# Reordering the tensor engine's per-unit work in the layer-0 attention loop, with the two score matmuls issued separately

A Trainium2 kernel in raw Bass, reviewed for correctness before it was run.

## The reference

~~~python
import numpy as np
import jax
import jax.numpy as jnp
def _softmax(x, axis=-1):
    return jax.nn.softmax(x, axis=axis)
def _gelu(x):
    return jax.nn.gelu(x, approximate=True)
def _silu(x):
    return jax.nn.silu(x)
def _sigmoid(x):
    return jax.nn.sigmoid(x)
def _layernorm(x, axis=-1, eps=1e-05):
    m = jnp.mean(x, axis=axis, keepdims=True)
    v = jnp.var(x, axis=axis, keepdims=True)
    return (x - m) / jnp.sqrt(v + eps)
def _scatter_add(tgt, idx, src, axis=0):
    return tgt.at[idx].add(src)
def _segment_sum(src, seg, n):
    return jax.ops.segment_sum(src, seg, n)
kernel_name = 'mk_seq_preln_d2_jaxref_r8_6e454f'
def setup_inputs(seed: int=0):
    np.random.seed(seed)
    _w = jnp.asarray
    def _L0_attn_setup():
        import jax, jax.numpy as jnp
        import numpy as np
        D_MODEL = 128
        NUM_HEADS = 16
        HEAD_DIM = D_MODEL // NUM_HEADS
        D_FF = 512
        EPS = 1e-05
        def layer_norm(x, gamma, beta):
            mu = jnp.mean(x, axis=-1, keepdims=True)
            var = jnp.mean((x - mu) ** 2, axis=-1, keepdims=True)
            return (x - mu) * jax.lax.rsqrt(var + EPS) * gamma + beta
        def apply_rope(t):
            S, d = (t.shape[-2], t.shape[-1])
            inv_freq = 1.0 / 10000.0 ** (jnp.arange(0, d, 2, dtype=jnp.float32) / d)
            angles = jnp.arange(S, dtype=jnp.float32)[:, None] * inv_freq[None, :]
            sin, cos = (jnp.sin(angles), jnp.cos(angles))
            tp = t.reshape(*t.shape[:-1], d // 2, 2)
            t0, t1 = (tp[..., 0], tp[..., 1])
            rot = jnp.stack([t0 * cos - t1 * sin, t0 * sin + t1 * cos], axis=-1)
            return rot.reshape(t.shape)
        key = jax.random.key(seed)
        ks = jax.random.split(key, 18)
        s = 0.02
        d, f = (D_MODEL, D_FF)
        return {'x': jax.random.normal(ks[0], (2, 256, d), dtype=jnp.float32), 'Wq': jax.random.normal(ks[1], (d, d), dtype=jnp.float32) * s, 'bq': jnp.zeros((d,), jnp.float32), 'Wk': jax.random.normal(ks[2], (d, d), dtype=jnp.float32) * s, 'bk': jnp.zeros((d,), jnp.float32), 'Wv': jax.random.normal(ks[3], (d, d), dtype=jnp.float32) * s, 'bv': jnp.zeros((d,), jnp.float32), 'Wo': jax.random.normal(ks[4], (d, d), dtype=jnp.float32) * s, 'bo': jnp.zeros((d,), jnp.float32), 'W1': jax.random.normal(ks[5], (d, f), dtype=jnp.float32) * s, 'b1': jnp.zeros((f,), jnp.float32), 'W2': jax.random.normal(ks[6], (f, d), dtype=jnp.float32) * s, 'b2': jnp.zeros((d,), jnp.float32), 'g1': jnp.ones((d,), jnp.float32), 'beta1': jnp.zeros((d,), jnp.float32), 'g2': jnp.ones((d,), jnp.float32), 'beta2': jnp.zeros((d,), jnp.float32)}
    _L0_attn_in = _L0_attn_setup()
    def _L0_ffn_setup():
        import jax, jax.numpy as jnp
        import numpy as np
        D_MODEL = 128
        D_HIDDEN = 512
        NUM_BANKS = 16
        NUM_SELECTED = 2
        key = jax.random.key(seed)
        ks = jax.random.split(key, 7)
        s = 0.02
        return {'tensor': jax.random.normal(ks[0], (4, 128, D_MODEL), dtype=jnp.float32), 'Wr': jax.random.normal(ks[1], (D_MODEL, NUM_BANKS), dtype=jnp.float32) * s, 'br': jnp.zeros((NUM_BANKS,), dtype=jnp.float32), 'W1': jax.random.normal(ks[2], (NUM_BANKS, D_MODEL, D_HIDDEN), dtype=jnp.float32) * s, 'b1': jnp.zeros((NUM_BANKS, D_HIDDEN), dtype=jnp.float32), 'W2': jax.random.normal(ks[3], (NUM_BANKS, D_HIDDEN, D_MODEL), dtype=jnp.float32) * s, 'b2': jnp.zeros((NUM_BANKS, D_MODEL), dtype=jnp.float32)}
    _L0_ffn_in = _L0_ffn_setup()
    def _L1_attn_setup():
        import jax, jax.numpy as jnp
        import numpy as np
        _J6 = jnp.array([[0, 0, 0, 0, 0, 1], [0, 0, 0, 0, -1, 0], [0, 0, 0, 1, 0, 0], [0, 0, 1, 0, 0, 0], [0, -1, 0, 0, 0, 0], [1, 0, 0, 0, 0, 0]], dtype=jnp.float32)
        _PI = jnp.array([0, 0, 0, 1, 1, 2])
        _PJ = jnp.array([1, 2, 3, 2, 3, 3])
        def exterior(p1, p2):
            L = p1[..., _PI] * p2[..., _PJ] - p1[..., _PJ] * p2[..., _PI]
            n = jnp.clip(jnp.linalg.norm(L, axis=-1, keepdims=True), 1e-12)
            return L / n
        key = jax.random.key(seed)
        ks = jax.random.split(key, 8)
        B, T, D, H = (2, 256, 128, 16)
        pd = 4
        s = 0.02
        return {'x': jax.random.normal(ks[0], (B, T, D), jnp.float32), 'w_qkv': jax.random.normal(ks[1], (3 * D, D), jnp.float32) * s, 'b_qkv': jnp.zeros((3 * D,), jnp.float32), 'w1_write': jax.random.normal(ks[2], (pd * H, D), jnp.float32) * s, 'w2_write': jax.random.normal(ks[3], (pd * H, D), jnp.float32) * s, 'w1_read': jax.random.normal(ks[4], (pd * H, D), jnp.float32) * s, 'w2_read': jax.random.normal(ks[5], (pd * H, D), jnp.float32) * s, 'w_out': jax.random.normal(ks[6], (D, D), jnp.float32) * s, 'b_out': jnp.zeros((D,), jnp.float32), 'decay_logits': jnp.full((H,), 4.6, jnp.float32), 'bias_scale': jnp.full((H,), 0.1, jnp.float32)}
    _L1_attn_in = _L1_attn_setup()
    def _L1_ffn_setup():
        import jax, jax.numpy as jnp
        import numpy as np
        TOP_K = 2
        key = jax.random.key(seed)
        ks = jax.random.split(key, 6)
        B, T, H, E, F = (2, 256, 128, 8, 512)
        s = 0.02
        return {'hidden_states': jax.random.normal(ks[0], (B, T, H), dtype=jnp.float32), 'router_w': jax.random.normal(ks[1], (E, H), dtype=jnp.float32) * s, 'w1': jax.random.normal(ks[2], (E, F, H), dtype=jnp.float32) * s, 'b1': jax.random.normal(ks[3], (E, F), dtype=jnp.float32) * s, 'w2': jax.random.normal(ks[4], (E, H, F), dtype=jnp.float32) * s, 'b2': jax.random.normal(ks[5], (E, H), dtype=jnp.float32) * s}
    _L1_ffn_in = _L1_ffn_setup()
    _d = {'L0_attn_x': _L0_attn_in['x'], 'L0_attn_Wq': _L0_attn_in['Wq'], 'L0_attn_bq': _L0_attn_in['bq'], 'L0_attn_Wk': _L0_attn_in['Wk'], 'L0_attn_bk': _L0_attn_in['bk'], 'L0_attn_Wv': _L0_attn_in['Wv'], 'L0_attn_bv': _L0_attn_in['bv'], 'L0_attn_Wo': _L0_attn_in['Wo'], 'L0_attn_bo': _L0_attn_in['bo'], 'L0_attn_W1': _L0_attn_in['W1'], 'L0_attn_b1': _L0_attn_in['b1'], 'L0_attn_W2': _L0_attn_in['W2'], 'L0_attn_b2': _L0_attn_in['b2'], 'L0_attn_g1': _L0_attn_in['g1'], 'L0_attn_beta1': _L0_attn_in['beta1'], 'L0_attn_g2': _L0_attn_in['g2'], 'L0_attn_beta2': _L0_attn_in['beta2'], 'L0_ffn_Wr': _L0_ffn_in['Wr'], 'L0_ffn_br': _L0_ffn_in['br'], 'L0_ffn_W1': _L0_ffn_in['W1'], 'L0_ffn_b1': _L0_ffn_in['b1'], 'L0_ffn_W2': _L0_ffn_in['W2'], 'L0_ffn_b2': _L0_ffn_in['b2'], 'L1_attn_w_qkv': _L1_attn_in['w_qkv'], 'L1_attn_b_qkv': _L1_attn_in['b_qkv'], 'L1_attn_w1_write': _L1_attn_in['w1_write'], 'L1_attn_w2_write': _L1_attn_in['w2_write'], 'L1_attn_w1_read': _L1_attn_in['w1_read'], 'L1_attn_w2_read': _L1_attn_in['w2_read'], 'L1_attn_w_out': _L1_attn_in['w_out'], 'L1_attn_b_out': _L1_attn_in['b_out'], 'L1_attn_decay_logits': _L1_attn_in['decay_logits'], 'L1_attn_bias_scale': _L1_attn_in['bias_scale'], 'L1_ffn_router_w': _L1_ffn_in['router_w'], 'L1_ffn_w1': _L1_ffn_in['w1'], 'L1_ffn_b1': _L1_ffn_in['b1'], 'L1_ffn_w2': _L1_ffn_in['w2'], 'L1_ffn_b2': _L1_ffn_in['b2']}
    _x0 = _d['L0_attn_x']
    _d['L0_attn_x'] = jax.random.normal(jax.random.fold_in(jax.random.key(seed), 1), (8, 512, 128), dtype=_x0.dtype)
    del _x0
    return _d
def reference(L0_attn_x, L0_attn_Wq, L0_attn_bq, L0_attn_Wk, L0_attn_bk, L0_attn_Wv, L0_attn_bv, L0_attn_Wo, L0_attn_bo, L0_attn_W1, L0_attn_b1, L0_attn_W2, L0_attn_b2, L0_attn_g1, L0_attn_beta1, L0_attn_g2, L0_attn_beta2, L0_ffn_Wr, L0_ffn_br, L0_ffn_W1, L0_ffn_b1, L0_ffn_W2, L0_ffn_b2, L1_attn_w_qkv, L1_attn_b_qkv, L1_attn_w1_write, L1_attn_w2_write, L1_attn_w1_read, L1_attn_w2_read, L1_attn_w_out, L1_attn_b_out, L1_attn_decay_logits, L1_attn_bias_scale, L1_ffn_router_w, L1_ffn_w1, L1_ffn_b1, L1_ffn_w2, L1_ffn_b2):
    def _L0_attn_ref(x, Wq, bq, Wk, bk, Wv, bv, Wo, bo, W1, b1, W2, b2, g1, beta1, g2, beta2):
        import jax, jax.numpy as jnp
        import numpy as np
        D_MODEL = 128
        NUM_HEADS = 16
        HEAD_DIM = D_MODEL // NUM_HEADS
        D_FF = 512
        EPS = 1e-05
        def layer_norm(x, gamma, beta):
            mu = jnp.mean(x, axis=-1, keepdims=True)
            var = jnp.mean((x - mu) ** 2, axis=-1, keepdims=True)
            return (x - mu) * jax.lax.rsqrt(var + EPS) * gamma + beta
        def apply_rope(t):
            S, d = (t.shape[-2], t.shape[-1])
            inv_freq = 1.0 / 10000.0 ** (jnp.arange(0, d, 2, dtype=jnp.float32) / d)
            angles = jnp.arange(S, dtype=jnp.float32)[:, None] * inv_freq[None, :]
            sin, cos = (jnp.sin(angles), jnp.cos(angles))
            tp = t.reshape(*t.shape[:-1], d // 2, 2)
            t0, t1 = (tp[..., 0], tp[..., 1])
            rot = jnp.stack([t0 * cos - t1 * sin, t0 * sin + t1 * cos], axis=-1)
            return rot.reshape(t.shape)
        B, S, d = x.shape
        H, hd = (NUM_HEADS, HEAD_DIM)
        x_norm = layer_norm(x, g1, beta1)
        q = (x_norm @ Wq + bq).reshape(B, S, H, hd).transpose(0, 2, 1, 3)
        k = (x_norm @ Wk + bk).reshape(B, S, H, hd).transpose(0, 2, 1, 3)
        v = (x_norm @ Wv + bv).reshape(B, S, H, hd).transpose(0, 2, 1, 3)
        q = apply_rope(q)
        k = apply_rope(k)
        q = q * (1.0 / jnp.sqrt(jnp.float32(hd)))
        scores = jnp.einsum('bhqd,bhkd->bhqk', q, k)
        attn = jax.nn.softmax(scores, axis=-1)
        out = jnp.einsum('bhqk,bhkd->bhqd', attn, v)
        out = out.transpose(0, 2, 1, 3).reshape(B, S, d)
        attn_out = out @ Wo + bo
        x = x + attn_out
        x_norm2 = layer_norm(x, g2, beta2)
        ffn = jax.nn.relu(x_norm2 @ W1 + b1) @ W2 + b2
        return x + ffn
    def _L0_ffn_ref(tensor, Wr, br, W1, b1, W2, b2):
        import jax, jax.numpy as jnp
        import numpy as np
        D_MODEL = 128
        D_HIDDEN = 512
        NUM_BANKS = 16
        NUM_SELECTED = 2
        logits = jnp.einsum('bsd,de->bse', tensor, Wr) + br
        probs = jax.nn.softmax(logits, axis=-1)
        topv, topi = jax.lax.top_k(probs, NUM_SELECTED)
        gate = jnp.sum(jax.nn.one_hot(topi, NUM_BANKS, dtype=tensor.dtype) * topv[..., None], axis=-2)
        h = jax.nn.relu(jnp.einsum('bsd,edh->bseh', tensor, W1) + b1)
        y = jnp.einsum('bseh,ehm->bsem', h, W2) + b2
        out = jnp.einsum('bse,bsem->bsm', gate, y)
        return out
    def _L1_attn_ref(x, w_qkv, b_qkv, w1_write, w2_write, w1_read, w2_read, w_out, b_out, decay_logits, bias_scale):
        import jax, jax.numpy as jnp
        import numpy as np
        _J6 = jnp.array([[0, 0, 0, 0, 0, 1], [0, 0, 0, 0, -1, 0], [0, 0, 0, 1, 0, 0], [0, 0, 1, 0, 0, 0], [0, -1, 0, 0, 0, 0], [1, 0, 0, 0, 0, 0]], dtype=jnp.float32)
        _PI = jnp.array([0, 0, 0, 1, 1, 2])
        _PJ = jnp.array([1, 2, 3, 2, 3, 3])
        def exterior(p1, p2):
            L = p1[..., _PI] * p2[..., _PJ] - p1[..., _PJ] * p2[..., _PI]
            n = jnp.clip(jnp.linalg.norm(L, axis=-1, keepdims=True), 1e-12)
            return L / n
        B, T, D = x.shape
        H = decay_logits.shape[0]
        dh = D // H
        pd = w1_write.shape[0] // H
        scale = dh ** (-0.5)
        qkv = (x @ w_qkv.T + b_qkv).reshape(B, T, 3, H, dh)
        qkv = jnp.transpose(qkv, (2, 0, 3, 1, 4))
        q, k, v = (qkv[0], qkv[1], qkv[2])
        std_logits = jnp.einsum('bhqd,bhkd->bhqk', q, k) * scale
        x_prev = jnp.concatenate([jnp.zeros((B, 1, D), x.dtype), x[:, :-1]], axis=1)
        w1 = (x_prev @ w1_write.T).reshape(B, T, H, pd)
        w2 = (x @ w2_write.T).reshape(B, T, H, pd)
        write_lines = exterior(w1, w2)
        r1 = (x @ w1_read.T).reshape(B, T, H, pd)
        r2 = (x @ w2_read.T).reshape(B, T, H, pd)
        read_lines = exterior(r1, r2)
        J_write = jnp.einsum('bthi,ij->bthj', write_lines, _J6)
        incidence = jnp.einsum('bqhp,bkhp->bhqk', read_lines, J_write)
        decays = jax.nn.sigmoid(decay_logits)
        pos = jnp.arange(T, dtype=x.dtype)
        diffs = pos[:, None] - pos[None, :]
        past = diffs > 0
        diffs_pos = jnp.where(past, diffs, 0.0)
        weights = decays[:, None, None] ** diffs_pos[None] * past[None].astype(x.dtype)
        bias = incidence * weights[None] * bias_scale[None, :, None, None]
        logits = std_logits + bias
        causal_mask = diffs < 0
        logits = jnp.where(causal_mask[None, None], -jnp.inf, logits)
        attn = jax.nn.softmax(logits, axis=-1)
        out = jnp.einsum('bhqk,bhkd->bqhd', attn, v).reshape(B, T, D)
        return out @ w_out.T + b_out
    def _L1_ffn_ref(hidden_states, router_w, w1, b1, w2, b2):
        import jax, jax.numpy as jnp
        import numpy as np
        TOP_K = 2
        x = hidden_states
        router_logits = jnp.einsum('bth,eh->bte', x, router_w)
        topk_values, topk_indices = jax.lax.top_k(router_logits, TOP_K)
        topk_weights = jax.nn.softmax(topk_values.astype(jnp.float32), axis=-1).astype(x.dtype)
        h1 = jnp.einsum('bth,efh->btef', x, w1) + b1
        h1 = jax.nn.gelu(h1, approximate=False)
        expert_outputs = jnp.einsum('btef,ehf->bteh', h1, w2) + b2
        gather_idx = topk_indices[..., None]
        topk_expert_outputs = jnp.take_along_axis(expert_outputs, gather_idx, axis=2)
        mixed_output = jnp.sum(topk_expert_outputs * topk_weights[..., None], axis=2)
        return mixed_output
    x = L0_attn_x
    x = x + _L0_attn_ref(_layernorm(x, axis=-1), L0_attn_Wq, L0_attn_bq, L0_attn_Wk, L0_attn_bk, L0_attn_Wv, L0_attn_bv, L0_attn_Wo, L0_attn_bo, L0_attn_W1, L0_attn_b1, L0_attn_W2, L0_attn_b2, L0_attn_g1, L0_attn_beta1, L0_attn_g2, L0_attn_beta2)
    x = x + _L0_ffn_ref(_layernorm(x, axis=-1), L0_ffn_Wr, L0_ffn_br, L0_ffn_W1, L0_ffn_b1, L0_ffn_W2, L0_ffn_b2)
    x = x + _L1_attn_ref(_layernorm(x, axis=-1), L1_attn_w_qkv, L1_attn_b_qkv, L1_attn_w1_write, L1_attn_w2_write, L1_attn_w1_read, L1_attn_w2_read, L1_attn_w_out, L1_attn_b_out, L1_attn_decay_logits, L1_attn_bias_scale)
    x = x + _L1_ffn_ref(_layernorm(x, axis=-1), L1_ffn_router_w, L1_ffn_w1, L1_ffn_b1, L1_ffn_w2, L1_ffn_b2)
    return x
_drawn_inputs = setup_inputs
def setup_inputs(seed=0):
    import zlib
    import numpy as np
    out = dict(_drawn_inputs(seed))
    spreads = {'L0_attn_bq': (0.0, 0.8),
     'L0_attn_bk': (0.0, 0.8),
     'L0_attn_bv': (0.0, 0.729),
     'L0_attn_bo': (0.0, 0.1),
     'L0_attn_b1': (0.0, 0.517),
     'L0_attn_b2': (0.0, 0.1),
     'L0_attn_g1': (1.0, 0.6),
     'L0_attn_beta1': (0.0, 0.8),
     'L0_attn_g2': (1.0, 0.6),
     'L0_attn_beta2': (0.0, 0.8),
     'L0_ffn_br': (0.0, 0.8),
     'L0_ffn_b1': (0.0, 0.8),
     'L0_ffn_b2': (0.0, 0.8),
     'L1_attn_b_qkv': (0.0, 0.731),
     'L1_attn_b_out': (0.0, 0.375),
     'L1_attn_decay_logits': (4.599999904632568, 0.6),
     'L1_attn_bias_scale': (0.10000000149011612, 0.6)}
    factors = {'L0_attn_Wq': 8.0,
     'L0_attn_Wk': 8.0,
     'L0_attn_Wv': 8.0,
     'L0_attn_Wo': 5.591,
     'L0_ffn_Wr': 7.529,
     'L0_ffn_W1': 8.0,
     'L0_ffn_W2': 8.0,
     'L1_attn_w_qkv': 8.0,
     'L1_attn_w1_write': 64.0,
     'L1_attn_w2_write': 64.0,
     'L1_attn_w1_read': 64.0,
     'L1_attn_w2_read': 64.0,
     'L1_attn_w_out': 4.554,
     'L1_ffn_router_w': 3.199,
     'L1_ffn_w1': 3.039,
     'L1_ffn_b1': 23.017,
     'L1_ffn_w2': 2.984,
     'L1_ffn_b2': 7.796}
    for name, (base, spread) in spreads.items():
        noise = np.random.default_rng([zlib.crc32(name.encode()), seed]).standard_normal(out[name].shape)
        drawn = base * np.exp(spread * noise) if base else spread * noise
        out[name] = jnp.asarray(drawn.astype(out[name].dtype))
    for name, factor in factors.items():
        out[name] = (out[name] * factor).astype(out[name].dtype)
    return out
~~~

## The kernel before

This version passed the check below.

Parts that the change does not touch are left out, as marked.

~~~python
from contextlib import ExitStack
import numpy as np
import concourse.bass as bass
from concourse import mybir
F32 = mybir.dt.float32
BF16 = mybir.dt.bfloat16
I32 = mybir.dt.int32
ALU = mybir.AluOpType
ACT = mybir.ActivationFunctionType
AX_X = mybir.AxisListType.X
P = 128
D = 128
B, S = 8, 512
T = S // P
H = 16
HD = D // H
QUAD = 4
F = 512
FC = F // P
E0, E1 = 16, 8
EPS = 1e-5
PARTS = 3
PAIRS = PARTS * PARTS
STACK = PAIRS * HD
NG = B * T
TOK = NG * P
CH = 2
CAP = TOK
ROW = D + 1
# ... lines 30 to 67 left out
def build(nc, ins, out):
    ctx = ExitStack()
    with ctx:
        def sb(name, shape, dt=F32):
            return ctx.enter_context(nc.sbuf_tensor(name, shape, dt))
        def dram(name, shape, dt):
            return nc.dram_tensor(name, shape, dt).ap()
        X = sb("X", [P, B * T, D])
# ... lines 76 to 79 left out
        XN = sb("XN", [P, T, D])
        YN = sb("YN", [P, T, D])
        YT = sb("YT", [P, S])
# ... lines 83 to 87 left out
        for tag in ("L0", "L1"):
            common[f"{tag}_loads"] = ctx.enter_context(nc.semaphore(f"{tag}_loads"))
            common[f"{tag}_put"] = [ctx.enter_context(nc.semaphore(f"{tag}_put{u}")) for u in range(1 if tag == "L0" else 2)]
            common[f"{tag}_scattered"] = [ctx.enter_context(nc.semaphore(f"{tag}_scattered{u}")) for u in range(4)]
        for name in ("loaded", "made"):
            common[name] = ctx.enter_context(nc.semaphore(name))
        common["L0_gate"] = sb("L0_gate", [P, CH, NG])
        load_inputs(nc, ins, common)
        for tag, E, attention in (("L0", E0, layer0_attention), ("L1", E1, layer1_attention)):
            with ExitStack() as inner:
                W1 = inner.enter_context(nc.sbuf_tensor(f"{tag}_W1", [P, E, F + FC + D], F32))
                W2 = inner.enter_context(nc.sbuf_tensor(f"{tag}_W2", [P, E, FC, D], F32))
# ... lines 100 to 144 left out
def norm_shift(pool, c, norm, i, j):
    pool.tensor_scalar(c["ns"][:, :], c["mv"][:, :, 0], -1.0, None, ALU.mult).then_inc(sem(norm["negated"]), 1)
    pool.wait_ge(*turn(norm["negated"], i, j + 1))
    pool.wait_ge(*turn(norm["rstd"], i, j + 1))
    pool.tensor_tensor(c["ns"][:, :], c["ns"][:, :], c["rstd"][:, :], ALU.mult).then_inc(sem(norm["shift"]), 1)
def norm_apply(act, c, norm, i, j, dst, src):
    act.wait_ge(*turn(norm["shift"], i, j + 1))
# ... lines 152 to 169 left out
class Route:
    def __init__(self, nc, ctx, c, tag, E):
        def sb(name, shape, dt=F32):
            return ctx.enter_context(nc.sbuf_tensor(f"{tag}_{name}", shape, dt))
# ... lines 174 to 218 left out
        self.flags = [ctx.enter_context(nc.semaphore(f"{tag}_{name}"))
                      for name in ("counted", "listed", "listed_t", "listing", "spread", "t_made")]
        self.counted, self.listed, self.listed_t, self.listing, self.spread, self.t_made = self.flags
        self.x_d = nc.dram_tensor(f"{tag}_xd", [E * CAP, ROW], F32).ap()
        self.y_d = nc.dram_tensor(f"{tag}_yd", [CH * TOK + (self.NT + E) * P, D], F32).ap()
# ... lines 224 to 238 left out
    def constants(self, pool, made):
        exact = dict(allow_small_or_imprecise_dtypes=True)
        E = self.E
# ... lines 242 to 285 left out
    def copy_tokens(self, act, i, bank):
        act.wait_ge(*turn(self.turned, i, 1))
        act.wait_ge(*turn(self.logits, i, 0))
        act.activation(self.XT[:, :], bank[:, :], ACT.Copy).then_inc(sem(self.copied), 1)
    def weigh(self, pe, i, bank):
        E = self.E
        for t in range(T):
            last = pe.matmul(bank[:, t * E:(t + 1) * E], self.XT[:, t * P:(t + 1) * P], self.wr[:, :], start=True, stop=True)
        last.then_inc(sem(self.logits), 1)
    def exponentials(self, act, i):
        act.wait_ge(*turn(self.steps, i, self.SHIFTED))
        if self.first:
            act.activation(self.ex[:, :, :], self.work[:, :, :], ACT.Exp).then_inc(sem(self.exped), 1)
        else:
            act.activation(self.ex[:, :, 0], self.red[:, 2, :], ACT.Exp).then_inc(sem(self.exped), 1)
    def rank(self, pe, i, bank):
        E = self.E
# ... lines 303 to 310 left out
    def choose(self, dve, i, part, bank):
# ... lines 312 to 327 left out
        if part == "a":
            self.n = 0
            raw = bank[:, 0:T * E].rearrange("p (t e) -> p t e", e=E)
            dve.wait_ge(*turn(self.logits, i, 1))
            if self.first:
                step(dve.tensor_tensor(key, raw, over(self.br[:, :], 1, T), ALU.add))
# ... lines 334 to 337 left out
        elif part == "b":
            if self.first:
                dve.wait_ge(*turn(self.exped, i, 1))
                step(dve.tensor_reduce(red[:, 1, :], self.ex[:, :, :], AX_X, ALU.add))
                step(dve.reciprocal(red[:, 2, :], red[:, 1, :]))
# ... lines 343 to 363 left out
        else:
# ... lines 365 to 368 left out
            if not self.first:
                dve.wait_ge(*turn(self.exped, i, 1))
                step(dve.tensor_scalar(red[:, 3, :], self.ex[:, :, 0], 1.0, None, ALU.add))
                step(dve.reciprocal(self.gate[:, 0, at], red[:, 3, :]))
# ... lines 373 to 387 left out
    def table(self, dve, list_bank, spread_bank):
# ... lines 389 to 404 left out
        L = E - 1
# ... lines 406 to 440 left out
def layer0_attention(nc, ins, c, r, expert_w1, expert_w2):
    with ExitStack() as ctx:
        def sb(name, shape, dt=F32):
            return ctx.enter_context(nc.sbuf_tensor(f"a_{name}", shape, dt))
        signals, flags = [], []
        def sig(name, per=1, start=1):
            signals.append((r.ctx.enter_context(nc.semaphore(f"a_{name}")), per, start))
            return signals[-1]
        def flag(name):
            flags.append(r.ctx.enter_context(nc.semaphore(f"a_{name}")))
            return flags[-1]
        NQ = H // QUAD
        UQ = 2 * QUAD
        UNITS = NQ * UQ
        AHEAD = 4
        BANKS = 3
        LOGITS = H * T
        X, XN, YN, YT, ident = c["X"], c["XN"], c["YN"], c["YT"], c["ident"]
        W = sb("W", [P, 6, D])
# ... lines 460 to 471 left out
        QS = w1_rows[0:KR0, 0:half_row].bitcast(BF16).rearrange("p (h s) -> p h s", h=H)
        KS = w1_rows[0:KR0, half_row:2 * half_row].bitcast(BF16).rearrange("p (h s) -> p h s", h=H)
# ... lines 474 to 476 left out
        V = sb("V", [P, T, H, 32])
        fresh = sb("fresh", [P, T, D])
        M = sb("M", [P, T, H])
# ... lines 480 to 482 left out
        PT = w2_rows.rearrange("p (j k s) -> p j k s", k=2, s=S)
        pvs = sb("pvs", [P, S])
        rec = sb("rec", [P, T, QUAD])
        AT = sb("AT", [P, T, D])
        ATT = sb("ATT", [P, S])
        XB = sb("XB", [P, B * T, D])
        XA = sb("XA", [P, T, D])
        XC = sb("XC", [P, T, D])
        ZN = sb("ZN", [P, T, D])
        ZT = sb("ZT", [P, S])
# ... lines 493 to 496 left out
        q_d = nc.dram_tensor("a_q", [PARTS, P, S], BF16).ap()
        k_d = nc.dram_tensor("a_k", [PARTS, P, S], BF16).ap()
        FB = [ctx.enter_context(nc.psum_tensor(f"a_F{n}", [P, S], F32)) for n in range(BANKS)]
        PC = ctx.enter_context(nc.psum_tensor("a_PC", [P, S], F32))
        ST = ctx.enter_context(nc.psum_tensor("a_ST", [P, 2, S], F32))
        PV = ctx.enter_context(nc.psum_tensor("a_PV", [P, S], F32))
        TB = ctx.enter_context(nc.psum_tensor("a_TB", [P, S], F32))
# ... lines 504 to 532 left out
        EARLY = {26: [("turned", 0)], 28: [("projected", 0)], 31: [("projected", 1)]}
        LATE = {0: [("projected", 2)], 3: [("projected", 3)], 12: [("v", 0)]}
        TAIL = {7: [("at", 0)], 8: [("wo", 0)], 13: [("z", 0)], 15: [("hidden", 0)], 16: [("hidden", 1)],
                19: [("hidden", 2)], 20: [("hidden", 3)], 23: [("ffn", 0)], 24: [("ffn", 1)]}
        ROUTE = {2: [("r_turned", 0)], 4: [("r_logits", 0)], 17: [("r_ranked", 0)]}
        CHOICES = {5: "a", 7: "b", 13: "c", 14: "d", 15: "e", 16: "f", 17: "g", 22: "h"}
        LATE_HIGHS, LATE_MIDS = {1: 0, 6: 1}, {3: 0, 8: 1}
        def pieces(u, tail, n1, n2, routed):
            return ([(kind, -2, n) for kind, n in ROUTE.get(u, []) if routed]
                    + [(kind, -1, n) for kind, n in TAIL.get(u, []) if tail]
                    + [(kind, 1, n) for kind, n in LATE.get(u, []) if n1]
                    + [(kind, 2, n) for kind, n in EARLY.get(u, []) if n2])
        readers = {"turned": (yT, lambda n: 1), "projected": (lifted, lambda n: n + 1), "v": (vdone, lambda n: 1),
# ... lines 546 to 548 left out
                   "r_ranked": (r.steps, lambda n: r.RANKED)}
        def order_of(tail, n1, n2, routed, before):
            uses = [use for u in range(UNITS) for use in pieces(u, tail, n1, n2, routed)]
            return dict(zip(uses, [before] + uses))
        FIRST = [("turned", 1, 0)] + [("projected", 1, n) for n in range(4)] + [("v", 1, 0)]
        SECOND = [use for u in range(UNITS) for use in pieces(u, False, False, True, False)]
        ROOMS = [PC, PV, TB, ST[:, 0, :], ST[:, 1, :]] + [FB[n][:, :] for n in range(BANKS)]
        opening = dict(zip(FIRST + SECOND, [None] * len(ROOMS) + FIRST + SECOND))
        bank_of = {use: ROOMS[k % len(ROOMS)] for k, use in enumerate(FIRST + SECOND)}
        LAST = [("r_turned", -2, 0), ("at", -1, 0), ("r_logits", -2, 0), ("wo", -1, 0), ("z", -1, 0), ("r_ranked", -2, 0)]
# ... lines 559 to 578 left out
        def has_quad(g, k, n1):
            return n1 or g + k < NQ
        def ahead(i, g, u, n1):
            k, n = 1 + (u + AHEAD) // UQ, (u + AHEAD) % UQ
            if not has_quad(g, k, n1):
# ... lines 584 to 606 left out
        def _(sp):
# ... lines 608 to 614 left out
            sp.wait_ge(const, 1)
            sp.dma_start(KS[STACK:KR0, :, :], spread(one)).then_inc(weights, 16)
            rows = ins["x"].rearrange("(n p) d -> p n d", p=P)
            sp.dma_start(X[:, 2 * T:, :], rows[:, 2 * T:, :]).then_inc(weights, 16)
# ... lines 619 to 643 left out
            def quad_scored(i, g):
                sp.wait_ge(*turn(scored, i, 2 * UQ * (g + 1)))
                hold()
            def stack_max(i, g):
# ... lines 648 to 658 left out
            stack_max(0, 0)
            def run(i, tail, n1, n2, routed, prev):
                stack_max(i, 1)
                if n1:
# ... lines 663 to 674 left out
            sp.wait_ge(*turn(filled, B - 1, LOGITS))
            sp.wait_ge(*turn(scored, B - 1, 2 * UNITS))
            sp.dma_start(expert_w1[:, :, F + FC:], ins["L0_b2"].partition_broadcast(P)).then_inc(loads, 16)
            sp.dma_start(expert_w1[:, :, F:F + FC], ins["L0_b1"]).then_inc(loads, 16)
# ... lines 679 to 686 left out
        def _(pool):
# ... lines 688 to 715 left out
            pool.wait_ge(weights, block_weights)
            def run(i, tail, n1, n2, routed, prev):
                if n1:
                    rest_of(pool, i + 1, 0)
# ... lines 720 to 727 left out
                if n2:
# ... lines 729 to 732 left out
                    norm_shift(pool, c, norm, i + 2, 1)
                if routed:
                    r.put_rows(pool, i - 2)
                if tail:
# ... lines 737 to 753 left out
        def _(act):
# ... lines 755 to 822 left out
            minus_max(0, 0)
            def run(i, tail, n1, n2, routed, prev):
                for g in range(NQ):
                    for j in range(UQ):
                        u = UQ * g + j
                        for kk in range(2):
                            act.wait_ge(*turn(scored, i, 2 * u + kk + 1))
                            act.wait_ge(*turn(pv, i, 2 * g - 1 + j // QUAD))
                            act.activation(PT[:, j, kk, :], ST[:, kk, :], ACT.Exp).then_inc(sem(exped), 1)
                        if j == 5 and has_quad(g, 1, n1):
                            minus_max(*next_quad(i, g))
                        for use in pieces(u, tail, n1, n2, routed):
                            evacuate(use, i)
                        if routed and u == 6:
                            r.exponentials(act, i - 2)
                        if tail and u == 11:
# ... lines 839 to 864 left out
        def _(dve):
# ... lines 866 to 878 left out
            def scale(i, j):
# ... lines 880 to 882 left out
                else:
                    dve.wait_ge(*turn(biased, i, 0))
                    norm_scale(dve, c, norm, i, j, lambda t: XN[:, t, :], x_tile(i))
                    norm_wait(dve, norm, i, 0)
            def values(i, PC=PC):
                dve.wait_ge(*turn(valued, i, 1))
                dve.wait_ge(*turn(vplaced, i, 0))
# ... lines 890 to 942 left out
            dve.wait_ge(firsts, 16 * FIRSTS)
            values(0, bank_of[("v", 1, 0)])
            measure(1, 1)
            scale(1, 1)
            spin(dve, 1, 0)
            dve.wait_ge(r_made, r.MADE)
            dve.wait_ge(weights, block_weights)
            for n in range(2 * UQ):
                maximum(0, n)
            part_max(0, 0)
            for n in range(2 * UQ, 2 * UQ + 2 * AHEAD):
                maximum(0, n)
            def run(i, tail, n1, n2, routed, prev):
                for g in range(NQ):
                    for j in range(UQ):
                        u = UQ * g + j
                        if j == 4:
                            if g:
                                attend(i, g - 1)
                            elif tail:
                                attend(i - 1, NQ - 1)
                        if ahead(i, g, j, n1):
                            b, ns = ahead(i, g, j, n1)
                            for n in ns:
                                maximum(b, n)
                        if j == 3 and has_quad(g, 1, n1):
                            part_max(*next_quad(i, g))
                        if n1 and u == 12:
                            values(i + 1)
                        if tail and u == 8:
                            residual(i - 1)
                        if tail and u == 9:
                            tail_measure(i - 1)
                        if tail and u == 24:
                            sum_up(i - 1)
                        if routed and u in CHOICES:
                            r.choose(dve, i - 2, CHOICES[u], PC)
                        if tail and u == 29:
                            route_measure(i - 1)
                        if tail and u == 31:
                            r.scale(dve, i - 1, range(0, 2), opening=not routed)
                        if routed and u == 1:
                            r.scale(dve, i - 2, range(2, T))
                        if n2 and u == 18:
# ... lines 987 to 1011 left out
        def _(pe):
# ... lines 1013 to 1015 left out
            def front(prev, use, i):
                if prev[use]:
                    kind, batch, n = prev[use]
                    pe.wait_ge(*turn(readers[kind][0], i + batch, readers[kind][1](n)))
            def piece(use, i, prev, PC=PC):
                kind, batch, n = use
                b = i + batch
# ... lines 1023 to 1073 left out
                    pe.matmul(PC[:, :], W1[:, n * P:(n + 1) * P], ZT[:, :], start=True, stop=True).then_inc(sem(hidden), 1)
                else:
                    if n == 0 or prev is closing:
                        front(prev, use, i)
                        pe.wait_ge(*turn(relu, b, FC))
                    for t in (2 * n, 2 * n + 1):
                        for k in range(FC):
                            last = pe.matmul(PC[:, t * D:(t + 1) * D], hT[:, k, t * P:(t + 1) * P], W2[:, k, :],
                                             start=(k == 0), stop=(k == FC - 1))
                    if n == 1:
                        last.then_inc(sem(ffn), 1)
                    elif prev is closing:
                        last.then_inc(half_ffn, 1)
            def logits(i, n):
                h, t = n // T, n % T
                if n % (QUAD * T) == 0:
                    g = h // QUAD
                    pe.wait_ge(*turn(stacked[g], i, per_turn(stacked[g])))
                pe.wait_ge(*turn(maxed, i, n - 2 if n >= BANKS else (0, -2, -1)[n]))
                pe.matmul(FB[n % BANKS][:, :], QS[0:STACK, h, t * P:(t + 1) * P], KS[0:STACK, h, :],
                          start=True, stop=True).then_inc(sem(filled), 1)
            def turn_max(i, g):
                pe.wait_ge(*turn(mlow, i, g + 1))
                pe.wait_ge(*turn(attn, i, g - 1))
                for t in range(T):
                    last = pe.matmul(TB[0:2 * QUAD, t * P:(t + 1) * P], parted[:, t, :], identb[:, :],
                                     start=True, stop=True)
                last.then_inc(sem(mturned), 1)
            def values(i, g, kt):
                if kt % 2 == 0:
                    pe.wait_ge(*turn(exped, i, 2 * UQ * g + UQ * (kt // 2 + 1)))
                if kt == 0:
                    pe.wait_ge(*turn(vplaced, i, 1))
                    pe.wait_ge(*turn(pvcopied, i, g))
                for j in range(QUAD):
                    last = pe.matmul(PV[32 * j:32 * j + 32, :], V[:, kt, QUAD * g + j, :],
                                     PT[:, QUAD * (kt // 2) + j, kt % 2, :], start=(kt == 0), stop=(kt == T - 1))
                if kt % 2:
                    last.then_inc(sem(pv), 1)
            def turn_values(i, g):
                pe.wait_ge(*turn(pvcopied, i, g + 1))
                pe.wait_ge(*turn(attn, i, g))
                for t in range(T):
                    last = pe.transpose(TB[:, t * P:(t + 1) * P], pvs[:, t * P:(t + 1) * P], ident[:, :])
                last.then_inc(sem(pvturned), 1)
            def scores(i, g, j):
                w, h = j // QUAD, QUAD * g + j % QUAD
                if j == 0:
                    pe.wait_ge(*turn(mstacked, i, 32 * (g + 1)))
                for kk in range(2):
                    kt = 2 * w + kk
                    pe.wait_ge(*turn(exped, i, 2 * (UQ * g + j) + kk - 1))
                    pe.matmul(ST[:, kk, :], KS[0:KR0, h, kt * P:(kt + 1) * P], QS[0:KR0, h, :],
                              start=True, stop=True).then_inc(sem(scored), 1)
            for use in FIRST + SECOND:
                piece(use, -1, opening, bank_of[use])
            for done in (turn(yT, 1, 1), turn(lifted, 1, len(SECOND) - 1), turn(vdone, 0, 1)):
                pe.wait_ge(*done)
            pe.wait_ge(weights, block_weights)
            pe.wait_ge(r_made, r.MADE)
            for n in range(2 * UQ):
                logits(0, n)
            turn_max(0, 0)
            for n in range(2 * UQ, 2 * UQ + 2 * AHEAD):
                logits(0, n)
            def run(i, tail, n1, n2, routed, prev):
                for g in range(NQ):
                    for j in range(UQ):
                        u = UQ * g + j
                        scores(i, g, j)
                        if j == 5 and has_quad(g, 1, n1):
                            turn_max(*next_quad(i, g))
                        if ahead(i, g, j, n1):
                            b, ns = ahead(i, g, j, n1)
                            for n in ns:
                                logits(b, n)
                        if j in (1, 2):
                            if g:
                                values(i, g - 1, j + 1)
                            elif tail:
                                values(i - 1, NQ - 1, j + 1)
                        if j in (5, 6):
                            values(i, g, j - 5)
                        for use in pieces(u, tail, n1, n2, routed):
                            piece(use, i, prev)
                        if j == 3:
                            if g:
                                turn_values(i, g - 1)
                            elif tail:
                                turn_values(i - 1, NQ - 1)
            turns(pe, run)
            values(B - 1, NQ - 1, 2)
            values(B - 1, NQ - 1, 3)
            turn_values(B - 1, NQ - 1)
            for use in LAST:
                piece(use, B, closing, last_bank[use])
            r.table_products(pe, TB, FB2)
PAST = 6
LATER = 5
LINES = H * PAST
QC = S + S // 2 + P
IR = STACK
KR1 = IR + PAIRS * PAST
NEG = -1.0e30
def layer1_attention(nc, ins, c, r, expert_w1, expert_w2):
    with ExitStack() as ctx:
        def sb(name, shape, dt=F32):
            return ctx.enter_context(nc.sbuf_tensor(f"c_{name}", shape, dt))
        signals, flags = [], []
        def sig(name, per=1, start=1):
            signals.append((r.ctx.enter_context(nc.semaphore(f"c_{name}")), per, start))
            return signals[-1]
        def flag(name):
            flags.append(r.ctx.enter_context(nc.semaphore(f"c_{name}")))
            return flags[-1]
        NQ = H // QUAD
        HALF = 64
        NEWTON = 3
        UQ = QUAD + 1
        SPOTS = 8
        BUFFERS = 4
        X, XN, ident = c["X"], c["XN"], c["ident"]
        WQ = sb("WQ", [P, 3 * D])
        WO = sb("WO", [P, D])
        WR = sb("WR", [P, 4 * LINES])
        WW = sb("WW", [P, 2, 2 * LINES])
        cols = sb("cols", [P, 2])
        qcol = sb("qcol", [P, 1])
        bv = sb("bv", [P, D])
        bo = sb("bo", [P, D])
        XT = sb("XT", [P, S + 1])
# ... lines 1205 to 1209 left out
        DQ = sb("DQ", [P, 4, H])
# ... lines 1211 to 1221 left out
        QS = sb("QS", [P, H, QC], BF16)
        KS = expert_w2[:, :, :, :].rearrange("p e f d -> p (e f d)").bitcast(BF16).rearrange("p (h s) -> p h s", s=S)
        QI = sb("QI", [HALF + PAIRS * PAST, QUAD, S], BF16)
        KI = sb("KI", [HALF + PAIRS * PAST, QUAD, S], BF16)
        V = sb("V", [P, T, H * (HD + 1) + 32 - HD - 1])
# ... lines 1227 to 1229 left out
        SD = sb("SD", [P, 2, QUAD, T, P])
        MD = sb("MD", [P, T, H])
        M = sb("M", [P, T, H])
# ... lines 1233 to 1235 left out
        PT = w1_rows[:, 0:(QUAD + 1) * 2 * S].rearrange("p (j k s) -> p j k s", k=2, s=S)
# ... lines 1237 to 1239 left out
        LP = [sb(f"LP{z}", [P, T, 4 * LINES]) for z in range(2)]
# ... lines 1241 to 1243 left out
        LQ = flat[:, 0:6 * LINES].rearrange("p (t n) -> p t n", n=LINES)
        LK = flat[:, 6 * LINES:(6 + T) * LINES].rearrange("p (t n) -> p t n", n=LINES)
        pvs = sb("pvs", [P, S])
        rec = sb("rec", [P, T, QUAD])
        AT = sb("AT", [P, T, D])
        ATT, XB = c["YT"], c["YN"]
        q_d = nc.dram_tensor("c_q", [PARTS, P, QC], BF16).ap()
        k_d = nc.dram_tensor("c_k", [PARTS, P, S], BF16).ap()
        r_d = nc.dram_tensor("c_r", [PARTS, LINES, S], BF16).ap()
        w_d = nc.dram_tensor("c_w", [PARTS, LINES, S], BF16).ap()
        rd_d = nc.dram_tensor("c_rd", [PARTS, LINES, QC], BF16).ap()
        wd_d = nc.dram_tensor("c_wd", [PARTS, LINES, S], BF16).ap()
        INC = ctx.enter_context(nc.psum_tensor("c_INC", [P, S], F32))
        DIAG = ctx.enter_context(nc.psum_tensor("c_DIAG", [P, S], F32))
        PAST31 = ctx.enter_context(nc.psum_tensor("c_PAST31", [P, S], F32))
        PAST2 = ctx.enter_context(nc.psum_tensor("c_PAST2", [P, S], F32))
        ST = ctx.enter_context(nc.psum_tensor("c_ST", [P, 2, S], F32))
        PV = ctx.enter_context(nc.psum_tensor("c_PV", [P, S], F32))
        TB = ctx.enter_context(nc.psum_tensor("c_TB", [P, S], F32))
        SPANS = [(0, 0, S), (S, 2 * P, S), (S + 2 * P, 3 * P, S)]
        PIECES = [(r_d, 0, S), (w_d, 0, S), (wd_d, 0, S), (rd_d, P, S), (rd_d, P + S, 2 * P)]
        IN = [2, 3, 0, 1, 2]
# ... lines 1266 to 1285 left out
        mhigh, mlow, mset = sig("mhigh", NQ), sig("mlow", NQ), sig("mset", NQ)
        scored, exped = sig("scored", UQ * NQ, UQ + 1), sig("exped", UQ * NQ)
        pv, pvcopied, pvturned, inv = sig("pv", NQ), sig("pvcopied", NQ), sig("pvturned", NQ), sig("inv", NQ)
        attn = sig("attn", NQ, 2)
        at_turned, attT, wo, biased, added = sig("at_turned"), sig("attT"), sig("wo"), sig("biased"), sig("added")
        NW = 11 + 1
# ... lines 1292 to 1295 left out
        EARLY = {21: [("turned", 0)], 22: [("qk", 0)], 23: [("qk", 1)]}
        EARLY.update({24 + n: [("points", n)] for n in range(8)})
        LATE = {4: [("v", 0)]}
        LATE.update({10 + n: [("line", n)] for n in range(5)})
        TAIL = {1: [("at", 0)], 2: [("wo", 0)]}
        ROUTE = {15: [("r_turned", 0)], 18: [("r_logits", 0)]}
        RANK = {6: [("r_ranked", 0)]}
        CHOICES = {(3, 1): 'cd', (3, 2): 'e', (3, 3): 'f'}
        MIDS, LMIDS = {24: 0, 25: 1}, {12 + n: n for n in range(5)}
        def pieces(p, tail, n1, n2, routed):
            return ([(kind, -1, n) for kind, n in TAIL.get(p, []) if tail]
                    + [(kind, -1, n) for kind, n in ROUTE.get(p, []) if tail]
                    + [(kind, -2, n) for kind, n in RANK.get(p, []) if routed]
                    + [(kind, 1, n) for kind, n in LATE.get(p, []) if n1]
                    + [(kind, 2, n) for kind, n in EARLY.get(p, []) if n2])
        readers = {"turned": (xT, lambda n: 1), "qk": (projected, lambda n: n + 1), "v": (vdone, lambda n: 1),
# ... lines 1312 to 1314 left out
                   "r_ranked": (r.steps, lambda n: r.RANKED)}
        def order_of(tail, n1, n2, routed, before):
            uses = []
            for g in range(NQ):
                for s in range(SPOTS):
                    uses += pieces(SPOTS * g + s, tail, n1, n2, routed)
                uses.append(("pv", 0, g))
            return dict(zip(uses, [before] + uses))
        OPEN = ([("turned", 1, 0)] + [("points", 1, n) for n in range(8)] + [("qk", 1, 0), ("qk", 1, 1), ("v", 1, 0)]
                + [("line", 1, n) for n in range(5)])
        NEXT = [use for p in range(SPOTS * NQ) for use in pieces(p, False, False, True, False)]
        ROOMS = [PV, INC, DIAG, PAST31, PAST2, TB, ST[:, 0, :], ST[:, 1, :]]
# ... lines 1327 to 1329 left out
        LAST = [("r_ranked", -2, 0)] + [(kind, -1, 0) for kind in ("at", "wo", "r_turned", "r_logits", "r_ranked")]
        closing = dict(zip(LAST, [("pv", -1, NQ - 1)] + LAST))
        BESIDE = [NEXT[0:3], NEXT[3:6], NEXT[6:9], NEXT[9:11]]
# ... lines 1333 to 1341 left out
        def has_quad(g, k, n1):
            return n1 or g + k < NQ
        def products(eng, i, z):
            eng.wait_ge(*turn(points, i, 4 * z + 4))
# ... lines 1346 to 1379 left out
        def _(sp):
# ... lines 1381 to 1391 left out
            sp.wait_ge(made2, 5)
            sp.dma_start(rd_d[:, :, 0:P].rearrange("a p s -> p a s"), QS[0:LINES, 0:PARTS, 0:P]).then_inc(weights, 16)
            sp.wait_ge(weights, 16 * NW)
            def hold():
# ... lines 1396 to 1420 left out
            def stack_qk(n, g):
                hs = slice(QUAD * g, QUAD * g + QUAD)
                stack_left(sp, QS[0:IR, hs, :], q_d, stacked[g], QUAD * g)
                stack_right(sp, KS[0:IR, hs, :], k_d, stacked[g], QUAD * g)
            def stack_lines(n, g):
                hs = slice(QUAD * g, QUAD * g + QUAD)
                stack_right(sp, KS[IR:KR1, hs, :], wd_d, stacked[g], QUAD * g)
                stack_left(sp, QS[IR:KR1, hs, :], rd_d, stacked[g], QUAD * g)
            def stack_points(n, g):
                rows = slice(HALF * (g % 2), HALF * (g % 2) + PAIRS * PAST)
                stack_left(sp, QI[rows, :, :], r_d, iced[g], QUAD * g)
                stack_right(sp, KI[rows, :, :], w_d, iced[g], QUAD * g)
            def quad_scored(i, g):
                sp.wait_ge(*turn(scored, i, UQ * (g + 1)))
                hold()
            def quad_logits(i, g):
# ... lines 1437 to 1456 left out
            stack_points(0, 2)
            def run(i, tail, n1, n2, routed, prev):
                if n1:
                    store_qk(i + 1)
# ... lines 1461 to 1481 left out
            loads = c["L1_loads"]
            sp.wait_ge(*turn(scored, B, 0))
            for n in range(4):
                es = slice(n * E1 // 4, (n + 1) * E1 // 4)
# ... lines 1486 to 1498 left out
        def _(pool):
# ... lines 1500 to 1535 left out
            def low_of(i, z):
                pool.wait_ge(*turn(mid, i, z + 1))
                pool.tensor_tensor(part[:, z, 2, :], rem[:, z, :], part[:, z, 1, :], ALU.subtract).then_inc(sem(low), 1)
            def put(i, ns):
                if i >= 0:
                    for n in ns:
                        r.put_row(pool, i, n)
            def prep(i, first=False, second=False):
# ... lines 1544 to 1588 left out
        def _(act):
# ... lines 1590 to 1650 left out
            def minus_max(i, g):
                act.wait_ge(*turn(mturned, i, g + 1))
                act.wait_ge(*turn(scored, i, UQ * (g - 1)))
                act.activation(less[0:2 * QUAD, g % 2, :], TB[0:2 * QUAD, :], ACT.Copy).then_inc(sem(mset), 1)
            def place_values(i):
# ... lines 1656 to 1680 left out
            minus_max(0, 0)
            def run(i, tail, n1, n2, routed, prev):
                def spot(g, s):
                    p = SPOTS * g + s
# ... lines 1685 to 1692 left out
                for g in range(NQ):
                    for j in range(UQ):
                        act.wait_ge(*turn(scored, i, UQ * g + j + 1))
                        act.wait_ge(*turn(pv, i, g))
                        act.activation(PT[:, j, :, :], ST[:, :, :], ACT.Exp).then_inc(sem(exped), 1)
                        if j < QUAD:
                            spot(g, 2 * j)
# ... lines 1700 to 1715 left out
        def _(dve):
            norm_measure(dve, c, norm, 0, 0, lambda t: X[:, t, :])
            dve.memset(V[:, :, :], 0.0).then_inc(made2, 1)
            dve.memset(QS[:, :, 0:P], 0.0).then_inc(made2, 1)
            dve.memset(XT[:, 0:1], 0.0).then_inc(made2, 1)
            dve.memset(three_halves[:, :, :], 1.5).then_inc(made2, 1)
# ... lines 1722 to 1757 left out
            def decay(i):
# ... lines 1759 to 1769 left out
                for kt in range(T - 1):
                    n = T - 1 - kt
                    dve.tensor_tensor(LQ[:, first:first + n, :].rearrange("p t (e h) -> p t e h", e=PAST),
                                      v[:, kt + 1:T], over(DQ[:, 0:n, :], 2, PAST), ALU.mult).then_inc(sem(decayed), 1)
                    first += n
                dve.tensor_tensor(LK[:, :, :].rearrange("p t (e h) -> p t e h", e=PAST),
                                  line[:, 1, :, :].rearrange("p t (e h) -> p t e h", e=PAST),
                                  over(over(DQ[:, 3, :], 1, PAST), 1, T), ALU.mult).then_inc(sem(decayed), 1)
            def values(i, PV=PV):
                dve.wait_ge(*turn(valued, i, 1))
                dve.wait_ge(*turn(vplaced, i, 0))
# ... lines 1781 to 1788 left out
            def maxima(i, h):
# ... lines 1790 to 1800 left out
                dve.wait_ge(*turn(inc_decayed, i, h + 1))
                dve.wait_ge(*turn(scored, i, UQ * (g - 1)))
                sd = SD[:, g % 2, h % QUAD, :, :]
                dve.tensor_tensor(sd, DIAG[:, :].rearrange("p (t k) -> p t k", k=P),
# ... lines 1805 to 1869 left out
            maxima(0, QUAD)
            def run(i, tail, n1, n2, routed, prev):
                for g in range(NQ):
                    if g:
# ... lines 1874 to 1924 left out
        def _(pe):
            prime(pe, signals[2::3])
            def front(prev, use, i):
                if prev[use]:
                    kind, batch, n = prev[use]
                    pe.wait_ge(*turn(readers[kind][0], i + batch, readers[kind][1](n)))
            def piece(use, i, prev, PV=PV):
                kind, batch, n = use
                b = i + batch
# ... lines 1934 to 1992 left out
                else:
# ... lines 1994 to 1998 left out
                    last.then_inc(sem(wo), 1)
            def logits(i, h):
                g = h // QUAD
                if h % QUAD == 0:
# ... lines 2003 to 2034 left out
            def diagonal(out, g, j, t):
                pe.matmul(out, SD[:, g % 2, j, t, :], ident[:, :], start=True, stop=False, is_transpose=True)
                return pe.matmul(out, pick[:, j, :], less[:, g % 2, t * P:(t + 1) * P], start=False, stop=True)
            def below(out, g, j, kt, q0, at):
                h, n = QUAD * g + j, out.shape[1]
                pe.matmul(out, pick[:, j, :], less[:, g % 2, q0:q0 + n], start=True, stop=False)
                return pe.matmul(out, KS[0:KR1, h, kt * P:(kt + 1) * P], QS[0:KR1, h, at:at + n], start=False, stop=True)
            def scores(i, g, j):
                if j == 0:
                    pe.wait_ge(*turn(mset, i, g + 1))
                pe.wait_ge(*turn(exped, i, UQ * g + j))
                if j < QUAD:
                    diagonal(ST[:, 0, 0:P], g, j, 0)
                    below(ST[:, 0, P:S], g, j, 0, P, P)
                    diagonal(ST[:, 1, 0:P], g, j, 1)
                    below(ST[:, 1, P:3 * P], g, j, 1, 2 * P, S)
                    diagonal(ST[:, 1, 3 * P:4 * P], g, j, 3).then_inc(sem(scored), 1)
                else:
                    for k in range(QUAD):
                        at = (k % 2) * 2 * P
                        diagonal(ST[:, k // 2, at:at + P], g, k, 2)
                        last = below(ST[:, k // 2, at + P:at + 2 * P], g, k, 2, 3 * P, S + 2 * P)
                    last.then_inc(sem(scored), 1)
            def values(i, g, kt, prev):
                if kt == 0:
                    pe.wait_ge(*turn(exped, i, UQ * g + QUAD))
                    if g == 0:
                        pe.wait_ge(*turn(vplaced, i, 1))
                    front(prev, ("pv", 0, g), i)
                if kt == 2:
                    pe.wait_ge(*turn(exped, i, UQ * (g + 1)))
                for j in range(QUAD):
                    if kt == 0:
# ... lines 2068 to 2098 left out
            logits(0, QUAD)
            def run(i, tail, n1, n2, routed, prev):
                def spot(g, s):
                    for use in pieces(SPOTS * g + s, tail, n1, n2, routed):
# ... lines 2103 to 2129 left out
def expert_tiles(nc, ins, c, r, W1, W2, out):
    tag, E, first, NT = r.tag, r.E, r.first, r.NT
    func = ACT.Relu if first else ACT.Gelu
    with ExitStack() as ctx:
        def sb(name, shape, dt=F32):
            return ctx.enter_context(nc.sbuf_tensor(f"{tag}_{name}", shape, dt))
        flags = []
        def flag(name):
            flags.append(ctx.enter_context(nc.semaphore(f"{tag}_{name}")))
# ... lines 2139 to 2142 left out
        GB, WB, YB, MB = 6, 4, len(c[f"{tag}_scattered"]), 4
# ... lines 2144 to 2154 left out
        PS = [ctx.enter_context(nc.psum_tensor(f"{tag}_P{n}", [P, S], F32)) for n in range(8)]
# ... lines 2156 to 2162 left out
        LOADS = 16 * (2 * 4 + 2)
        HERE = B - LATER if first else B
# ... lines 2165 to 2304 left out
_HEAD_ROWS_A = [2, 3, 1, 0, 2, 0]
_HEAD_ROWS_B = [3, 1, 2, 3, 0, 1]
_LINE_A = [0, 0, 0, 1, 1, 2]
_LINE_B = [1, 2, 3, 2, 3, 3]
def rotary():
# ... lines 2310 to 2312 left out
    cos = np.tile(np.repeat(np.cos(angle), 2, axis=1), (1, H)).T
    sin = np.tile(np.repeat(np.sin(angle), 2, axis=1) * np.tile(f([-1, 1]), HD // 2), (1, H)).T
# ... lines 2315 to 2358 left out
def kernel(**inputs):
# ... lines 2360 to 2365 left out
    ins = {n: nc.dram_tensor(f"in_{n}", a.shape, _mybir.dt.from_np(a.dtype), kind="ExternalInput").ap()
           for n, a in laid.items()}
    out = nc.dram_tensor("out_x", (B * S, D), F32, kind="ExternalOutput").ap()
# ... lines 2369 to 2372 left out
~~~

## The change

Within each unit of the layer-0 attention loop, the tensor engine issued both score matmuls back to back. It therefore sat waiting for the second half of `ST` to be freed by the exponential before doing other work. The change gives `scores` a `kk` argument and puts independent work between the two halves: the attention-value matmuls where the unit has them, otherwise the unit's side piece. The look-ahead `logits` and `turn_max` follow the second half, with `turn_max` now after the logits. Arithmetic, buffers and semaphore counts are meant to stay the same.

~~~diff
--- before.py
+++ after.py
@@ -1115,17 +1115,16 @@
                 pe.wait_ge(*turn(attn, i, g))
                 for t in range(T):
                     last = pe.transpose(TB[:, t * P:(t + 1) * P], pvs[:, t * P:(t + 1) * P], ident[:, :])
                 last.then_inc(sem(pvturned), 1)
-            def scores(i, g, j):
+            def scores(i, g, j, kk):
                 w, h = j // QUAD, QUAD * g + j % QUAD
-                if j == 0:
+                if j == 0 and kk == 0:
                     pe.wait_ge(*turn(mstacked, i, 32 * (g + 1)))
-                for kk in range(2):
-                    kt = 2 * w + kk
-                    pe.wait_ge(*turn(exped, i, 2 * (UQ * g + j) + kk - 1))
-                    pe.matmul(ST[:, kk, :], KS[0:KR0, h, kt * P:(kt + 1) * P], QS[0:KR0, h, :],
-                              start=True, stop=True).then_inc(sem(scored), 1)
+                kt = 2 * w + kk
+                pe.wait_ge(*turn(exped, i, 2 * (UQ * g + j) + kk - 1))
+                pe.matmul(ST[:, kk, :], KS[0:KR0, h, kt * P:(kt + 1) * P], QS[0:KR0, h, :],
+                          start=True, stop=True).then_inc(sem(scored), 1)
             for use in FIRST + SECOND:
                 piece(use, -1, opening, bank_of[use])
             for done in (turn(yT, 1, 1), turn(lifted, 1, len(SECOND) - 1), turn(vdone, 0, 1)):
                 pe.wait_ge(*done)
@@ -1139,24 +1138,29 @@
             def run(i, tail, n1, n2, routed, prev):
                 for g in range(NQ):
                     for j in range(UQ):
                         u = UQ * g + j
-                        scores(i, g, j)
+                        b, ns = ahead(i, g, j, n1) or (i, [])
+                        uses = pieces(u, tail, n1, n2, routed)
+                        valued_here = j in (5, 6) or (j in (1, 2) and (g or tail))
+                        scores(i, g, j, 0)
+                        if j in (1, 2) and g:
+                            values(i, g - 1, j + 1)
+                        elif j in (1, 2) and tail:
+                            values(i - 1, NQ - 1, j + 1)
+                        elif j in (5, 6):
+                            values(i, g, j - 5)
+                        else:
+                            for use in uses:
+                                piece(use, i, prev)
+                        scores(i, g, j, 1)
+                        for n in ns:
+                            logits(b, n)
                         if j == 5 and has_quad(g, 1, n1):
                             turn_max(*next_quad(i, g))
-                        if ahead(i, g, j, n1):
-                            b, ns = ahead(i, g, j, n1)
-                            for n in ns:
-                                logits(b, n)
-                        if j in (1, 2):
-                            if g:
-                                values(i, g - 1, j + 1)
-                            elif tail:
-                                values(i - 1, NQ - 1, j + 1)
-                        if j in (5, 6):
-                            values(i, g, j - 5)
-                        for use in pieces(u, tail, n1, n2, routed):
-                            piece(use, i, prev)
+                        if valued_here:
+                            for use in uses:
+                                piece(use, i, prev)
                         if j == 3:
                             if g:
                                 turn_values(i, g - 1)
                             elif tail:
~~~

## The check

The check is the build for the chip, then a run in the instruction-level simulator with its race detector on. The run must end, and the outputs must be finite and agree with the reference within bounds. The ways it can end:

A. it passes
B. a data race: two accesses to the same memory (SBUF, PSUM or DRAM) that nothing orders, a PSUM bank conflict among them
C. a semaphore race: a wait that different increments can meet, or an increment or clear that is not ordered with a wait and can change what the wait sees
D. deadlock or hang: instructions wait on each other for ever, whether the build finds the cycle, the simulator stops, or the run times out
E. NaN or inf turns up in an output or on the way
F. wrong values: finite, but they differ from the reference by more than the check allows
G. a read of memory that was never written or still holds another tile's data, or an access out of bounds
H. the build refuses the kernel: no space, an operand or instruction that the hardware rules do not allow, or a check of the builder such as low-precision accumulation
I. the chip stops the program with an error

## The review, before the run

**What moves.** Only the PE stream changes. In unit u the old order was both scores, `turn_max`, `logits`, `values`, pieces. The new order is score 0, then `values` or the pieces, then score 1, `logits`, `turn_max`, and the pieces if the unit had values. The main risk is a cycle: a wait in the middle now runs before `scores(u,1)` and `logits(u)`. At that point ACT can finish unit u-1 and `exp(u,0)`. DVE can finish unit u-1 and, when j==4, `attend`.

**Counts.** `scored` still rises twice per unit, kk 0 then 1. The waits `2 * (UQ * g + j) + kk - 1` are unchanged: 2u-1 and 2u, the two exps of unit u-1. `mstacked` is still awaited once per quad. `ahead(...) or (i, [])` covers the empty case. `valued_here` matches the if/elif chain, including g == 0 without `tail`, so each piece is issued exactly once. No unit holds two pieces.

**Pieces now in the middle (not j 5, 6, nor j 1, 2 with values).**
- u=0 `projected 2` needs `lifted` from ACT unit 31 of the previous trip. `scores(31,1)` is already issued.
- u=3 needs ACT unit 0 or 2. u=4 `r_logits` follows the evacuation in ACT unit 3.
- u=7 `at` needs `attend` (DVE u=4) and the router-logits reader, which choice "a" supplies at DVE u=5. Logits through unit 6 are issued.
- u=8 `wo` needs ACT unit 7. u=12 `v` needs `residual`, DVE u=8.
- u=15, 16, 20, 23 need ACT units 13, 15, 19, 20. u=19 needs the ranking step, choice "g" at DVE u=17 when routed, or ACT unit 16.
- u=24 has no wait. u=28 and u=31 need ACT units 26 and 28.

Every visible producer is in an earlier unit. `z` (13), `r_ranked` (17), `turned` (26) and, with `tail`, `r_turned` (2) stay after the logits.

**Values in the middle.** At j=5, `exped` must reach 16g+8, the exps of j 0 to 3. `scores(5,0)` already waited for the first exp of j=4. At j=1, all of quad g-1 must be exped, and `scores(1,0)` already waited for an exp of quad g. `pvcopied(i,g)` was awaited by `turn_values` at j=3. ACT needs `pv` at 2g-1 or 2g; those come at j=6 of the previous quad and j=2, now slightly earlier.

**`turn_max` after `logits`.** At j=5 the logits need maxima through the first one of unit 4. DVE does that after `attend`, which needs `turn_values` at j=3. ACT blocks in `minus_max` until `turn_max`, but nothing visible in those logits waits on that ACT step. DVE rewrites `parted` at j=3 of the next quad, after maxima whose logits follow `turn_max`.

**Banks.** `FB`, `PC`, `ST` (two), `PV` and `TB` fill eight separate banks. The `PV` group stays open across score matmuls, but those start only in `ST`, so no `first_mm` clears its bits; the Trainium skill's PSUM page limits the clear to the written bank and quadrants. `TB` keeps its guards: `attn` before `turn_max`, and `mstacked` at j=0 puts the `minus_max` read before `turn_values`.

**Operands.** `QS`/`KS` are restacked after `quad_scored`, which counts the last score of the quad. The logits of a quad precede its scores. `PT` is guarded by `pv`, `ST` by `exped`. None uses a piece or `pv` as proof that `scores(u,1)` ended.

**Least trusted place.** `pe.wait_ge(*turn(vplaced, i, 1))` in `values(i,0,0)` at u=5 now comes before `scores(5,1)` and `logits(5)`. The producer is not shown. If ACT placed V after its unit-5 exps, or DVE after its unit-5 maxima, the trip would hang. Placement can start once `pv` of the previous batch ends at u=2, so units 3 to 4 or Pool are natural, and units 3 to 4 are safe.

**Numerics and build.** Same matmuls, shapes and start/stop flags. No other visible code calls layer-0 `scores`.

Chances: A 84%, B 4%, C 2%, D 7%, E 0.5%, F 1%, G 0.5%, H 0.5%, I 0.5%.

Forecast: A.

## The result

The version passed the check. It also gave the right result on a Trainium2 chip.

## Why

The change only reorders the PE stream. Score matmuls, side pieces, `logits` and `values` keep their waits, increments and flags. The main ways it could fail are that a wait which now runs earlier depends on PE work it used to follow (the second score, the logits or `turn_max`), or that a reader relied on the old order.

**`values` in the middle.** For kt == 0 the wait is `pe.wait_ge(*turn(exped, i, 2 * UQ * g + UQ * (kt // 2 + 1)))`. With UQ = 8 that is 16g + 8, the exps of j = 0 to 3. It runs at j = 5, after `scores(i, g, 5, 0)`, whose own wait is `2 * (UQ * g + j) + kk - 1` = 16g + 9. The later wait is therefore already met.

At j = 1 of quad g + 1, kt == 2 wants 16g + 16, and `scores(..., 1, 0)` has already waited for 16g + 17. With `tail`, the first quad does the same across batches.

Placing the same kt = 0 group in the middle of j = 3 would have broken it (not run). In PE order, `values` would wait for 16g + 8 and the second score of j = 3 would stand behind it. ACT would hold the eighth exp of the quad until that score arrived. Each would wait for the other.

**Pieces in the middle.** ACT does both exps of a unit and then `evacuate(use, i)`. A piece that waits for ACT's evacuation of an earlier unit needs no score that PE has not already issued. At u = 4, for example, `r_logits` follows `("projected", 3)` of u = 3 where `n1` holds.

On the DVE side, `at` at u = 7 needs `attend` in unit 4 and, where routed, choice "a" in unit 5. As far as the printed lines show, both need logits from earlier units only. Pieces at u = 13, 17 and 26, and at u = 2 with `tail`, stay behind the logits because `valued_here` is true there. The units in `EARLY`, `LATE`, `TAIL` and `ROUTE` are all different, so a unit has at most one piece, and each piece is issued once.

**Order of the two scores.** ACT reads `ST[:, kk, :]` after `turn(scored, i, 2 * u + kk + 1)`, a bare count. The new code still issues kk = 0 first. Issuing kk = 1 first would have met the first wait with the wrong half written (not run). SP's `turn(scored, i, 2 * UQ * (g + 1))` still counts through the last score of the quad.

**`logits` before `turn_max`.** Logits at u ≥ 0 are n = 24 + 2u and 25 + 2u, because 24 are issued before the first trip. At the j = 5 units the second waits for 23 + 2u maxima, counted from the start of the batch, the last of which is the first maximum of unit u − 1. At u = 5 that is DVE's unit 4. There `attend` runs first where it applies, and the `turn_values` it depends on is issued at j = 3. No visible wait in those logits depends on ACT's `minus_max`.

**PSUM.** The `PV` group stays open across scores, as it did before the change, but scores write only `ST`. Per the Trainium skill's PSUM page, a starting matmul clears bits only in the bank and quadrants it writes, so the `PV` partial sums stand. The two halves of `ST` are separate 2 KiB banks, so ACT may read one while PE fills the other.

**Not settled.** The producer of `vplaced` is in lines left out. The pass shows only that it does not depend on the second score or the logits of unit 5 in a way that blocks. Other left-out waits are covered only by the same result. Whether the new order is faster was not shown.

## On a chip

The check counts a PSUM bank conflict as a data race, and none was reported; the Trainium skill's PSUM page says that on the chip two engines meeting in one bank and quadrant raise an error and can damage data. Here the code keeps `ST`, `PV`, `TB`, `PC` and `FB` in separate banks, with semaphores on each, and the reported chip run gave the right result.

## The review in hindsight

The forecast was right. The deciding step was to ask what ACT and DVE can have finished when PE stands between the two scores, and then to place each moved wait against that limit: "Every visible producer is in an earlier unit." The counts 16g+8 against the wait already taken by `scores(5,0)` settled the `exped` wait of `values` at j = 5 with numbers.

The least-trusted place, `vplaced`, was well chosen. Its producer is in lines left out, and the review said so. The phrase "units 3 to 4 or Pool are natural" was a guess, and the pass does not confirm which it is, only that nothing blocks.

One sentence claims more than could be checked: "None uses a piece or `pv` as proof that `scores(u,1)` ended." With many lines of the other engines left out, this could be said only of the visible readers. It did no harm to the forecast.

## What to carry to other kernels

When work is moved between two halves of a step on one engine, list what every other engine can have finished at that point, and check that each moved wait is met by that and not by the second half. Compare counts: a moved `wait_ge` cannot newly block if an earlier `wait_ge` of the same engine on the same semaphore, with no clear or decrement between, already asked for as much. Check also that counted increments still come in the order their reader assumes, and that a PSUM group left open across the moved work shares no bank and quadrant with a matmul that starts a new group.
